# A change to a kernel

A Trainium2 kernel in raw Bass. Each change is traced through the code before it is run; then its result is given, and at the end why.

## The inputs

From the reference program:

~~~python
kernel_name = 'mk_vit_tower_d1_tok_img768_r4_ff21cc'
~~~

The reference program's inputs, by name, type and shape:

~~~text
x: float32 [32, 3, 96, 96]
L0_tok_ln_weight: float32 [3840]
L0_tok_ln_bias: float32 [3840]
L0_tok_proj_weight: float32 [192, 3840]
L0_tok_proj_bias: float32 [192]
L0_attn_time_decay: float32 [192]
L0_attn_time_first: float32 [192]
L0_attn_mix_k: float32 [192]
L0_attn_mix_v: float32 [192]
L0_attn_mix_r: float32 [192]
L0_attn_Wk: float32 [192, 192]
L0_attn_Wv: float32 [192, 192]
L0_attn_Wr: float32 [192, 192]
L0_attn_Wo: float32 [192, 192]
L0_ffn_gate_weight: float32 [16, 192]
L0_ffn_Wg: float32 [16, 768, 192]
L0_ffn_Wu: float32 [16, 768, 192]
L0_ffn_Wd: float32 [16, 192, 768]
L0_ffn_Ws_g: float32 [384, 192]
L0_ffn_Ws_u: float32 [384, 192]
L0_ffn_Ws_d: float32 [192, 384]
~~~

## The kernel

This version passes the check below. Parts that the changes do not touch are left out, as marked.

~~~python
import concourse.bass as bass
from concourse import mybir
from contextlib import ExitStack
B, CH, HW, PATCH = 32, 3, 96, 16
SEG = (HW // PATCH) ** 2
T = B * SEG
C = 192
CB = C - 128
PD = PATCH * PATCH * 5 * CH
WIN = CH * ((PATCH + 2) ** 2 - 4)
KC = 120
NJ = WIN // KC
NT = T // 128
NS = T // SEG + T // SEG // 2
SA = B
HT = T // 2
E, TOPK = 16, 2
CAP = -(-T // E * TOPK)
HC = CAP // 2
F = 4 * C
FM = F // 128
FS = F * 2 // 4
FSM = FS // 128
XSC = 256.0
WSC = 2048.0
XH = 4 * 128 + 2 * E
FD = FM * C
WE = 2 * F + F + FD
WX = 2 * (2 * F + FD) + 2 * F
RING = 4
ROUNDS = 15
LN_EPS = 1e-5
NEG = -1e38
def vit_tower_kernel(nc, xwin, wshift, kconst, proj_b, chan, wattn, gate_t, wshared, wexp_gu, wexp_d, wexp_last, out):
    fp32 = mybir.dt.float32
    f16 = mybir.dt.float16
    bf16 = mybir.dt.bfloat16
    i32 = mybir.dt.int32
    u32 = mybir.dt.uint32
    ALU = mybir.AluOpType
    ACT = mybir.ActivationFunctionType
    AX = mybir.AxisListType
    ds = bass.ds
    ctx = ExitStack()
    with ctx:
        def sb(name, shape, dt=fp32):
            return ctx.enter_context(nc.sbuf_tensor(name, shape, dt))
        def sem(name):
            return ctx.enter_context(nc.semaphore(name))
        xrows = nc.dram_tensor("xrows", (T, XH // 2), i32).ap()
        SL = NS * (SEG + 1)
        R1 = sb("R1", [128, NJ * T + NJ * 5 * C])
        R2 = sb("R2", [128, 5 * SL])
        Xs = R1[0:KC, 0:NJ * T].rearrange("p (j t) -> p j t", j=NJ)
        Ws = R1[0:KC, NJ * T:NJ * T + NJ * 5 * C].rearrange("p (j s c) -> p j s c", j=NJ, s=5)
        Xq = R2[0:KC, 0:2 * T].rearrange("p (b t) -> p b t", b=2)
        sqs = R2[0:KC, 2 * T:3 * T]
        o_lb = 3 * T
        lbp = R2[0:KC, o_lb:o_lb + 10 * C].rearrange("p (b s c) -> p b s c", b=2, s=5)
        lbs = R2[0:KC, o_lb + 10 * C:o_lb + 15 * C].rearrange("p (s c) -> p s c", s=5)
        KCN = sb("KCN", [KC, NJ, 11])
        ones = sb("ones", [128, 128])
        pbr = sb("pbr", [1, C])
        csum = sb("csum", [128, 2, C])
        st = sb("st", [128, 8, NT])
        nmu, ex2, musq, rstd0, rstd1, rstd2, half = (st[:, k, :] for k in range(7))
        bst = sb("bst", [128, NT, 6])
        bag = sb("bag", [128, NT, 2])
        h = sb("h", [128, NT, C])
        xn = sb("xn", [128, NT, C])
        XW = sb("XW", [128, NT * XH // 2], i32)
        Wc = XW[0:KC, 0:NJ * (C + 1)].bitcast(fp32).rearrange("p (j c) -> p j c", j=NJ)
        xr = XW[:].bitcast(f16).rearrange("p (i c) -> p i c", i=NT)
        ident = sb("ident", [128, 128])
        ident16 = sb("ident16", [128, 128], f16)
        chn = sb("chn", [128, 2, 5])
        mix1 = sb("mix1", [128, 2, 3])
        wdec = sb("wdec", [128, 2])
        early = sb("early", [128, 1])
        WA = sb("WA", [128, 8, C])
        WG = sb("WG", [128, 2, E])
        GZ = sb("GZ", [128, 3, 8, 128], f16)
        WGs = sb("WGs", [128, 2, E])
        WGh = sb("WGh", [128, 3, E], f16)
        WS = sb("WS", [128, 2 * (2 * FS + FSM * C) + 2 * FS], f16)
        ring = sb("ring", [128, RING, WX], f16)
        def slot(R, k):
            return R[:, k * SL:(k + 1) * SL].rearrange("p (s t) -> p s t", s=NS)
        def flat(R, k, n=NS * SEG):
            return R[:, k * SL:k * SL + n]
        xt, dx = flat(R2, 0), flat(R2, 1)
        xm = [flat(R2, 2 + m) for m in range(3)]
        kp, mm, cc, aa, bb, vv, bv, er = (slot(R1, k) for k in range(8))
        rf = ring[:].rearrange("p r w -> p (r w)").bitcast(fp32)
        num, den, e1, e2, nn, wp = (slot(rf, k) for k in range(6))
# ... lines 96 to 105 left out
        def carve(n, dt=None):
            a = R1[:, o[0]:o[0] + n]
            o[0] += n
            return a if dt is None else a.bitcast(dt)
# ... lines 110 to 131 left out
        o[0] += 4 * C
        xg = R1[0:HC, o[0]:o[0] + 4 * XH].bitcast(f16).rearrange("p (b h c) -> p b h c", b=4, h=2)
        o[0] += 4 * XH
        xgi = xg.bitcast(i32)
        xgT = R1[:, o[0]:o[0] + 4 * CAP].bitcast(f16).rearrange("p (b k t) -> p b k t", b=2, k=4)
        o[0] += 4 * CAP
        raw = R1[:, o[0]:o[0] + 2 * WE].rearrange("p (b w) -> p b w", b=2)
        o[0] += 2 * WE
        assert o[0] <= NJ * T + NJ * 5 * C
        o_hid = 2 * T + 3 * FSM * 384
        sg = R2[:, o_hid:o_hid + FM * CAP].rearrange("p (m t) -> p m t", m=FM)
        hf = R2[:, o_hid + FM * CAP:o_hid + 2 * FM * CAP].rearrange("p (m t) -> p m t", m=FM)
        hT = R2[:, 0:2 * FM * CAP].bitcast(f16).rearrange("p (b x m t) -> p b x m t", b=2, x=2, m=FM)
        assert o_hid + 2 * FM * CAP <= 5 * SL
        small = sb("small", [128, 40])
        cands = sb("cands", [128, 2, 4], i32)
        flip = sb("flip", [128, 1], i32)
        trial = sb("trial", [128, ROUNDS + 1, 4], i32)
        cnt = sb("cnt", [128, 3], bf16)
        same = sb("same", [128, 128], bf16)
        before = sb("before", [128, 128], bf16)
        samef = sb("samef", [128, 2, 128])
        ids = sb("ids", [HC, 16], f16)
        emask = sb("emask", [128, E])
        amask = sb("amask", [128, 4])
        rmask = sb("rmask", [128, E, 2])
        idx = sb("idx", [HC, 2 * E], u32)
        ps = ctx.enter_context(nc.psum_tensor("ps", [128, 8, 512], fp32))
        s_kc = sem("s_kc")
        s_xw = [sem(f"s_xw{j}") for j in range(NJ)]
        s_ws = [sem(f"s_ws{j}") for j in range(NJ)]
        s_pb = sem("s_pb")
        s_ch = sem("s_ch")
        s_wa = sem("s_wa")
        s_wg = sem("s_wg")
        s_rawS = sem("s_rawS")
        s_raw = {x: [sem(f"s_raw{x}{k}") for k in range(2)] for x in "GDR"}
        s_hi = {x: sem(f"s_hi{x}") for x in "GDR"}
        s_lo = {x: sem(f"s_lo{x}") for x in "GDR"}
        s_shi = sem("s_shi")
        s_slo = sem("s_slo")
        s_xhi = sem("s_xhi")
        s_xlo2 = sem("s_xlo2")
# ... lines 175 to 187 left out
        s_xlo = sem("s_xlo")
        s_gwh = sem("s_gwh")
        s_hs = sem("s_hs")
        s_hhi = sem("s_hhi")
        s_hf = sem("s_hf")
        s_hhi_s = sem("s_hhi_s")
        s_const = sem("s_const")
        s_ones = sem("s_ones")
        s_acc = sem("s_acc")
        s_wc = sem("s_wc")
        s_xq = sem("s_xq")
        s_sq = sem("s_sq")
        s_lbp = sem("s_lbp")
        s_lb = sem("s_lb")
        s_mixp = sem("s_mixp")
        s_mixr = sem("s_mixr")
        s_tok = sem("s_tok")
        s_b = sem("s_b")
        s_var = [sem(f"s_var{k}") for k in range(3)]
        s_rs = [sem(f"s_rs{k}") for k in range(3)]
        s_pl = sem("s_pl")
        s_xn = [sem(f"s_xn{k}") for k in range(2)]
        s_tp = [sem(f"s_tp{k}") for k in range(2)]
        s_xt = [sem(f"s_xt{k}") for k in range(2)]
        s_mix = sem("s_mix")
        s_w = sem("s_w")
        s_pad = sem("s_pad")
# ... lines 215 to 250 left out
        scores = xr[:, :, 512:XH].bitcast(fp32)
        def split_hi(a, w, to, f, d, c0=0, c1=None):
            c1 = 2 * f + d if c1 is None else c1
            return a.activation(to[:, c0:c1], w[:, c0:c1], ACT.Copy, scale=WSC)
        def split_hi_last(a, w, to, f, d, u):
            n, p = 2 * f + d, 64 * u
            return a.activation(to[p:p + 64, 2 * n + f * u:2 * n + f * u + f], w[p:p + 64, n:n + f], ACT.Copy, scale=WSC)
        def split_lo(v, w, to, f, d, c0=0, c1=None):
            n = 2 * f + d
            c1 = n if c1 is None else c1
            return v.scalar_tensor_tensor(to[:, n + c0:n + c1], w[:, c0:c1], WSC, to[:, c0:c1], ALU.mult, ALU.subtract)
        def split_lo_last(v, w, to, f, d, u):
            n, p, q = 2 * f + d, 64 * u, 64 - 64 * u
            c = 2 * n + f * u
            return v.scalar_tensor_tensor(to[q:q + 64, c:c + f], w[p:p + 64, n:n + f], WSC, to[p:p + 64, c:c + f],
                                          ALU.mult, ALU.subtract)
        shared_work = [("hidden", c) for c in range(3)]
# ... lines 268 to 271 left out
        def tokcol(i):
            return i // 2, 256 * (i % 2)
        wexp = {"G": wexp_gu, "D": wexp_d, "R": wexp_last}
        ln_parts = ((0, 4), (4, NT))
        groups = ((0, 0, SA // 2), (0, SA // 2, SA), (1, SA, NS))
        second = (0, 2, 1)
        def transposed_out(copy, j):
            return copy(xt2[:, 2 * (j % 2):2 * (j % 2) + 2, 512 * (j // 2):512 * (j // 2) + 512],
                        ps[:, j, :].bitcast(f16).rearrange("p (k t) -> p k t", k=2))
        def views(s0, s1):
            return (lambda x: x[:, s0:s1, :].rearrange("p s t -> p (s t)"), lambda x: x[:, s0:s1, 1:],
                    lambda x: x[:, s0:s1, 0:SEG])
        def times_ids(eng, k):
            g4 = slice(4 * k, 4 * k + 4)
            eng.tensor_tensor(A1[:, g4, :], A0[:, g4, :], ids[:, g4].unsqueeze(2).to_broadcast([HC, 4, 128]),
                              ALU.mult).then_inc(s_a1[k], 1)
        @block.sync
        def _(sp):
            sp.dma_start(KCN[:], kconst).then_inc(s_kc, 16)
            sp.dma_start(chn[:], chan).then_inc(s_ch, 16)
            for j in range(NJ):
                sp.dma_start(Ws[:, j], wshift[:, j]).then_inc(s_ws[j], 16)
                sp.dma_start(Xs[:, j], xwin[:, j]).then_inc(s_xw[j], 16)
            sp.dma_start(pbr[:], proj_b).then_inc(s_pb, 16)
            sp.dma_start(WA[:], wattn).then_inc(s_wa, 16)
            sp.dma_start(WG[:], gate_t).then_inc(s_wg, 16)
            sp.wait_ge(s_y, 3)
            sp.dma_start(raw[:, 1, 0:3 * FS + FSM * C], wshared).then_inc(s_rawS, 16)
            for b in range(2):
                if b:
                    sp.wait_ge(s_slo, 1)
                for x, (c0, c1) in parts.items():
                    sp.dma_start(raw[:, b, c0:c1], wexp[x][b]).then_inc(s_raw[x][b], 16)
            sp.wait_ge(s_row, 1)
            sp.dma_start(xrows.rearrange("(i p) c -> p i c", p=128), XW[:].rearrange("p (i c) -> p i c", i=NT)).then_inc(s_rowd, 16)
            for n in range(3):
                sp.wait_ge(s_ysh, 3 * (n + 1))
                sp.dma_start(out[384 * n:384 * (n + 1), :].rearrange("(i p) c -> p i c", p=128),
                             h[:, 3 * n:3 * n + 3]).then_inc(s_yd, 16)
            wpair = {x: w.rearrange("(g b) p w -> g b p w", b=2) for x, w in wexp.items()}
            with sp.Fori(1, E // 2) as pair:
                for b in range(2):
                    for x, (c0, c1) in parts.items():
                        sp.wait_ge(s_lo[x], pair * 2 + (b - 1))
                        sp.dma_start(raw[:, b, c0:c1], wpair[x][ds(pair, 1), b].rearrange("a p w -> p (a w)")).then_inc(s_raw[x][b], 16)
        @block.gpsimd
        def _(pool):
            g = nc.gpsimd
            g.memset(half, -0.5)
            g.memset(ones[:], 1.0).then_inc(s_ones, 1)
            g.memset(ident[:], 1.0).then_inc(s_pl, 1)
            g.memset(samef[:], 1.0).then_inc(s_pl, 1)
            g.memset(GZ[:], 0.0).then_inc(s_pl, 1)
            pool.wait_ge(s_pl, 3)
            g.affine_select(out=ident[:], in_=ident[:], compare_op=ALU.is_equal, fill=0.0, base=0,
                            pattern=[[-1, 128]], channel_multiplier=1).then_inc(s_const, 1)
            sv = samef[:, 0, :].rearrange("p (e s) -> p e s", e=E)
            g.affine_select(out=sv, in_=sv, compare_op=ALU.is_ge, fill=0.0, base=0,
                            pattern=[[-8, E], [0, 8]], channel_multiplier=1).then_inc(s_pl, 1)
            pool.wait_ge(s_pl, 4)
            g.affine_select(out=sv, in_=sv, compare_op=ALU.is_ge, fill=0.0, base=7,
                            pattern=[[8, E], [0, 8]], channel_multiplier=-1).then_inc(s_pl, 1)
            pool.wait_ge(s_pl, 5)
# ... lines 335 to 337 left out
            g.tensor_copy(same[:], samef[:, 0, :])
            pool.wait_ge(s_const, 1)
            g.tensor_copy(ident16[:], ident[:])
            g.tensor_copy(before[:], samef[:, 1, :]).then_inc(s_const, 1)
            g.iota(ids[:].rearrange("p (h s) -> p h s", h=2), pattern=[[HC, 2], [CAP, 8]], base=0,
                   channel_multiplier=1, allow_small_or_imprecise_dtypes=True).then_inc(s_const, 1)
            g.memset(trial[:], 0).then_inc(s_const, 1)
            pool.wait_ge(s_const, 4)
            for b in range(ROUNDS):
                for c in range(1, 4):
                    last = g.memset(trial[:, b, c:c + 1], c << (2 * (ROUNDS - 1 - b)))
            last.then_inc(s_const, 1)
            for j in range(NJ):
                pool.wait_ge(s_lbp, j + 1)
                if j == 0:
                    g.tensor_copy(lbs, lbp[:, 0]).then_inc(s_lb, 1)
                else:
                    pool.wait_ge(s_lb, j)
                    g.tensor_tensor(lbs, lbs, lbp[:, j % 2], ALU.add).then_inc(s_lb, 1)
            g.memset(wp[:, :, 1:], 0.0)
            g.memset(wp[:, :, 0], NEG).then_inc(s_pad, 1)
            for k, (v, r) in enumerate(((ex2, rstd0), (bag[:, :, 1], rstd1), (bag[:, :, 1], rstd2))):
                if k == 2:
                    pool.wait_ge(s_gwh, 2)
                    for w in range(3):
                        for s in range(8):
                            last = g.tensor_copy(GZ[:, w, s, :].rearrange("p (e q) -> p e q", e=E)[:, :, s], WGh[:, w, :])
                    last.then_inc(s_gz, 1)
                    for n, k_ in enumerate(second):
                        q, s0, s1 = groups[k_]
                        fl, cur, prev = views(s0, s1)
# ... lines 369 to 379 left out
                for j, (i0, i1) in enumerate(ln_parts):
                    pool.wait_ge(s_var[k], j + 1 if k else 1)
                    g.tensor_scalar(r[:, i0:i1], v[:, i0:i1], LN_EPS, 1.0 if k < 2 else XSC ** -2, ALU.add,
                                    ALU.mult).then_inc(s_pl, 1)
                    pool.wait_ge(s_pl, 7 + 2 * k + j)
# ... lines 385 to 396 left out
                if k == 1:
                    for q, (c0, c1) in enumerate(((0, T), (T, T + HT))):
                        pool.wait_ge(s_mixp, q + 1)
                        g.tensor_tensor(xm[2][:, c0:c1], xm[2][:, c0:c1], xt[:, c0:c1], ALU.add).then_inc(s_mixr, 1)
            for i in range(NT):
                pool.wait_ge(s_xhi, i + 1)
# ... lines 403 to 435 left out
            def gather(e):
                if e >= 4:
                    pool.wait_ge(s_yo, e - 3)
                for hh in range(2):
                    g.indirect_dma_start(xgi[:, e % 4, hh, :], None, xrows,
                                         bass.IndirectOffsetOnAxis(idx[:, 2 * e + hh:2 * e + hh + 1], 0)).then_inc(s_xg[e % 4], 16)
            def scatter(e):
                pool.wait_ge(s_yo, e + 1)
                if e:
                    pool.wait_ge(s_add[0], e * 16)
                    pool.wait_ge(s_add[1], e * 16)
                for hh in range(2):
                    g.indirect_dma_start(out, bass.IndirectOffsetOnAxis(idx[:, 2 * e + hh:2 * e + hh + 1], 0),
                                         yo[:, e % 2, hh, :], None, compute_op=ALU.add).then_inc(s_add[hh], 16)
# ... lines 450 to 455 left out
                    g.tensor_tensor(hT[:, e % 2, 1, 3 * q:3 * q + 3, :], hf[:, 3 * q:3 * q + 3, :],
                                    hT[:, e % 2, 0, 3 * q:3 * q + 3, :], ALU.subtract).then_inc(s_h, 1)
                if e:
                    scatter(e - 1)
                if e + 3 < E:
                    gather(e + 3)
            scatter(E - 1)
            pool.wait_ge(s_add[0], 16 * E)
            pool.wait_ge(s_add[1], 16 * E)
        @block.scalar
        def _(act):
            a = nc.scalar
            for j in range(NJ):
                act.wait_ge(s_xw[j], 16)
                if j >= 2:
                    act.wait_ge(s_sq, j - 1)
                a.activation(Xq[:, j % 2, :], Xs[:, j, :], ACT.Square).then_inc(s_xq, 1)
                if j == 0:
                    act.wait_ge(s_kc, 16)
                act.wait_ge(s_ws[j], 16)
                if j >= 2:
                    act.wait_ge(s_lb, j - 1)
                for s in range(5):
                    last = a.activation(lbp[:, j % 2, s, :], Ws[:, j, s, :], ACT.Copy, scale=KCN[:, j, 5 + s:6 + s])
                last.then_inc(s_lbp, 1)
            act.wait_ge(s_ch, 16)
            a.activation(wdec[:], chn[:, :, 3], ACT.Exp).then_inc(s_w, 1)
            act.wait_ge(s_tp[0], 4)
            a.copy(xt[:, 0:512], ps[:, 0, :])
            a.copy(xt[0:64, T:T + 512], ps[0:64, 3, :])
            act.wait_ge(s_tp[0], 8)
            a.copy(xt[:, 512:1024], ps[:, 1, :])
            a.copy(xt[0:64, T + 512:T + HT], ps[0:64, 4, 0:64])
            a.copy(xt[64:128, T:T + 448], ps[0:64, 4, 64:512])
            act.wait_ge(s_tp[0], 9)
            a.copy(xt[:, 1024:T], ps[:, 2, 0:128]).then_inc(s_xt[0], 1)
            a.copy(xt[64:128, T + 448:T + HT], ps[0:64, 5, 0:128]).then_inc(s_xt[0], 1)
            act.wait_ge(s_mix, 5)
            for q, (c0, c1) in enumerate(((0, T), (T, T + HT))):
                a.activation(xm[2][:, c0:c1], dx[:, c0:c1], ACT.Copy, scale=mix1[:, q, 2:3]).then_inc(s_mixp, 1)
            act.wait_ge(s_pad, 4)
            def region(n):
                return ps[:, n % 8, 0:288].rearrange("p (s t) -> p s t", t=SEG)
            def keys_or_values(x, n0):
                for n in range(n0, n0 + 6):
                    q = n % 6
                    act.wait_ge(s_proj, n + 1)
                    a.copy(x[:, 8 * q:8 * q + 8, 1:SEG + 1], region(n)).then_inc(s_ev, 1)
            def exponentials(k_):
                q, s0, s1 = groups[k_]
                for k, x in enumerate((aa, bb, e1, e2)):
                    act.wait_ge(s_arg, 4 * k_ + k + 1)
                    a.activation(x[:, s0:s1, 1:], x[:, s0:s1, 1:], ACT.Exp).then_inc(s_exp, 1)
# ... lines 509 to 518 left out
            for i in range(NT):
                act.wait_ge(s_xn[1], i + 1)
                a.copy(xr[:, i, 0:C], xn[:, i, :])
                a.copy(xr[:, i, C:256], xn[:, i, 128:C]).then_inc(s_xhi, 1)
            for j in (0, 2):
                act.wait_ge(s_tp[1], 4 * (j // 2 + 1))
                transposed_out(a.copy, j).then_inc(s_xt[1], 1)
            act.wait_ge(s_tp[1], NT)
            a.copy(xt2[:, :, 1024:T], ps[:, 4, 0:256].bitcast(f16).rearrange("p (k t) -> p k t", k=4)).then_inc(s_xt[1], 1)
            act.wait_ge(s_rawS, 16)
            split_hi(a, raw[:, 1, :], WS, FS, FSM * C)
# ... lines 530 to 532 left out
            def first_hi(x):
                c0, c1 = parts[x]
                act.wait_ge(s_raw[x][0], 16)
                a.activation(raw[:, 0, c0:c1], raw[:, 0, c0:c1], ACT.Copy, scale=WSC).then_inc(s_scl, 1)
                act.wait_ge(s_scl, 1 + "RGD".index(x))
                if x == "R":
                    for u in range(2):
                        p, n = 64 * u, 2 * F + FD
                        last = a.copy(ring[p:p + 64, 0, 2 * n + F * u:2 * n + F * u + F], raw[p:p + 64, 0, n:n + F])
                else:
                    last = a.copy(ring[:, 0, c0:c1], raw[:, 0, c0:c1])
                last.then_inc(s_hi[x], 1)
            act.wait_ge(s_sl, 1)
            a.activation(sc, ps[:, 6, 0:CAP], ACT.Exp, scale=-1.0 / (XSC * WSC)).then_inc(s_es, 1)
            act.wait_ge(s_st, 1)
            a.activation(scores, ps[:, 7, 0:NT * E].rearrange("p (i e) -> p i e", i=NT), ACT.Exp,
                         scale=-1.0 / (XSC * WSC)).then_inc(s_est, 1)
            for c in range(3 * FSM):
                n, m = c // FSM, c % FSM
                act.wait_ge(s_gu, c + 1)
                if n:
                    act.wait_ge(s_hs, c + 1 - FSM)
                a.activation(sgs[:, m, :], ps[:, 2 * (c % 2), 0:384], ACT.Silu, scale=1.0 / (XSC * WSC)).then_inc(s_ssg, 1)
                act.wait_ge(s_hs, c + 1)
                if n and m == 0:
                    act.wait_ge(s_dn, 3 * n)
                a.copy(hsT[:, 0, m, :], hsf[:, m, :]).then_inc(s_hhi_s, 1)
            def xg_out(b):
                a.copy(xgT[:, b, :, :], ps[:, 4, 0:2 * CAP].bitcast(f16).rearrange("p (k t) -> p k t", k=4)).then_inc(s_xgs, 1)
            for x in "RGD":
                first_hi(x)
# ... lines 564 to 571 left out
            def gates(g4, k):
# ... lines 573 to 578 left out
                for q in range(2):
                    act.wait_ge(s_eg, 2 * e + q + 1)
                    a.activation(sg[:, 3 * q:3 * q + 3, :], ps[:, q, 0:3 * CAP].rearrange("p (m t) -> p m t", m=3),
                                 ACT.Silu, scale=1.0 / (XSC * WSC)).then_inc(s_sg, 1)
                    if q == 0:
                        if ahead:
                            act.wait_ge(s_raw["R"][b], landed)
                            split_hi_last(a, raw[:, b, :], to, F, FD, 0)
                        if not (static and e < 2):
                            act.wait_ge(s_ed, e - 1)
                    act.wait_ge(s_hf, 2 * e + q + 1)
                    a.copy(hT[:, b, 0, 3 * q:3 * q + 3, :], hf[:, 3 * q:3 * q + 3, :]).then_inc(s_hhi, 1)
                    if q == 0 and ahead:
                        split_hi_last(a, raw[:, b, :], to, F, FD, 1).then_inc(s_hi["R"], 1)
                if not (static and e == E - 1):
                    act.wait_ge(s_xgt, e + 2)
                    xg_out(1 - b)
                if ahead:
                    for x in "GD":
                        act.wait_ge(s_raw[x][b], landed)
                        split_hi(a, raw[:, b, :], to, F, FD, *parts[x]).then_inc(s_hi[x], 1)
            for k in range(4):
                gates(0, k)
            with act.Fori(1, E // 4 - 1) as g4:
                for k in range(4):
                    gates(g4, k)
            for k in range(4):
                gates(E // 4 - 1, k)
        @block.vector
        def _(dve):
            v = nc.vector
            dve.wait_ge(s_kc, 16)
            v.tensor_copy(Wc[:, :, C], KCN[:, :, 10])
            for j in range(NJ):
                dve.wait_ge(s_ws[j], 16)
                v.tensor_scalar(Wc[:, j, 0:C], Ws[:, j, 0, :], KCN[:, j, 0:1], None, ALU.mult).then_inc(s_acc, 1)
                for s in range(1, 5):
                    dve.wait_ge(s_acc, 4 * j + s)
                    v.scalar_tensor_tensor(Wc[:, j, 0:C], Ws[:, j, s, :], KCN[:, j, s:s + 1], Wc[:, j, 0:C],
                                           ALU.mult, ALU.add).then_inc(s_acc if s < 4 else s_wc, 1)
                dve.wait_ge(s_xq, j + 1)
                if j == 0:
                    v.tensor_scalar(sqs, Xq[:, 0, :], KCN[:, 0, 10:11], None, ALU.mult).then_inc(s_sq, 1)
                else:
                    dve.wait_ge(s_sq, j)
                    v.scalar_tensor_tensor(sqs, Xq[:, j % 2, :], KCN[:, j, 10:11], sqs, ALU.mult,
                                           ALU.add).then_inc(s_sq, 1)
            v.memset(small[:], 0.0)
            dve.wait_ge(s_const, 1)
            v.tensor_reduce(emask[:], ident[:].rearrange("p (a e) -> p e a", e=E), AX.X, ALU.add)
            v.tensor_reduce(rmask[:], ident[:].rearrange("p (h a e) -> p e h a", h=2, a=4), AX.X, ALU.add)
            v.tensor_reduce(amask[:], ident[:].rearrange("p (h a e) -> p a h e", h=2, a=4), AX.XY, ALU.add).then_inc(s_mask, 1)
            dve.wait_ge(s_tok, 1)
            v.tensor_scalar(nmu[:, 0:8].rearrange("p (a b) -> p a b", b=2),
                            ps[:, 0:4, :].rearrange("p a (b c) -> p a b c", b=2)[:, :, :, C], -1.0 / PD, None, ALU.mult)
            v.tensor_scalar(nmu[:, 8:9], ps[:, 4, C:C + 1], -1.0 / PD, None, ALU.mult).then_inc(s_b, 1)
            v.tensor_copy(csum[:, 0, :], ps[:, 5, 0:C]).then_inc(s_b, 1)
            dve.wait_ge(s_b, 2)
            v.tensor_tensor(musq, nmu, nmu, ALU.mult).then_inc(s_b, 1)
            for i in range(NT):
                b, c = tokcol(i)
                if i == 5:
                    dve.wait_ge(s_tok, 2)
                    dve.wait_ge(s_b, 3)
                    v.scalar_tensor_tensor(ex2, ps[:, 6, 0:NT], 1.0 / PD, musq, ALU.mult, ALU.subtract).then_inc(s_var[0], 1)
                v.scalar_tensor_tensor(h[:, i, :], csum[:, 0, :], nmu[:, i:i + 1], ps[:, b, c:c + C],
                                       ALU.mult, ALU.add).then_inc(s_b, 1)
            dve.wait_ge(s_tok, 3)
            v.tensor_copy(csum[:, 1, :], ps[:, 7, 0:C]).then_inc(s_b, 1)
            dve.wait_ge(s_b, 4 + NT)
            def tile_stats(k, i):
                v.bn_stats(bst[:, i, :], h[:, i, :]).then_inc(s_bn, 1)
            def aggregate(k, i0, i1):
                for i in range(i0, i1):
                    dve.wait_ge(s_bn, NT * (k - 1) + i + 1)
                    last = v.bn_aggr(bag[:, i, :], bst[:, i, :])
                last.then_inc(s_var[k], 1)
            def normalise(k, r, j):
                dve.wait_ge(s_rs[k], j + 1)
                dve.wait_ge(s_var[k], j + 1)
                for i in range(*ln_parts[j]):
                    v.tensor_scalar(xn[:, i, 0:C], h[:, i, :], bag[:, i, 0:1], r[:, i:i + 1],
                                    ALU.subtract, ALU.mult).then_inc(s_xn[k - 1], 1)
            for j, (i0, i1) in enumerate(ln_parts):
                dve.wait_ge(s_rs[0], j + 1)
                for i in range(i0, i1):
                    v.scalar_tensor_tensor(h[:, i, :], h[:, i, :], rstd0[:, i:i + 1], csum[:, 1, :],
                                           ALU.mult, ALU.add).then_inc(s_b, 1)
                for i in range(i0, i1):
                    dve.wait_ge(s_b, 5 + NT + i)
                    tile_stats(1, i)
                aggregate(1, i0, i1)
# ... lines 671 to 694 left out
            def step(ins):
                u[0] += 1
                ins.then_inc(s_v, 1)
                dve.wait_ge(s_v, u[0])
            dve.wait_ge(s_pad, 4)
            for n, (q, s0, s1) in enumerate(groups):
# ... lines 701 to 704 left out
                step(v.scalar_tensor_tensor(cur(nn), cur(kp), chn[:, q, 4:5], prev(mm), ALU.add, ALU.subtract))
                v.tensor_scalar(cur(aa), cur(cc), 0.0, None, ALU.min).then_inc(s_arg, 1)
                v.tensor_scalar(cur(bb), cur(cc), -1.0, 0.0, ALU.mult, ALU.min).then_inc(s_arg, 1)
                v.tensor_scalar(cur(e1), cur(nn), -1.0, 0.0, ALU.mult, ALU.min).then_inc(s_arg, 1)
                v.tensor_scalar(cur(e2), cur(nn), 0.0, None, ALU.min).then_inc(s_arg, 1)
            for n, k_ in enumerate(second):
                q, s0, s1 = groups[k_]
# ... lines 712 to 730 left out
            for i0, i1 in ln_parts:
                for i in range(i0, i1):
                    dve.wait_ge(s_at, min(NT, i // 2 * 2 + 2))
                    v.tensor_tensor(h[:, i, :], h[:, i, :], ps[:, i // 2, 256 * (i % 2):256 * (i % 2) + C],
                                    ALU.add).then_inc(s_res, 1)
# ... lines 736 to 754 left out
            def expert_lo(x, e, slot_, b):
                dve.wait_ge(s_hi[x], e + 1)
                if isinstance(e, int) and e == 1:
                    dve.wait_ge(s_lo[x], 1)
                if x == "R":
                    split_lo_last(v, raw[:, b, :], ring[:, slot_, :], F, FD, 0)
                    last = split_lo_last(v, raw[:, b, :], ring[:, slot_, :], F, FD, 1)
                else:
                    last = split_lo(v, raw[:, b, :], ring[:, slot_, :], F, FD, *parts[x])
                last.then_inc(s_lo[x], 1)
            r = [0]
            def rs(ins):
                r[0] += 1
                ins.then_inc(s_r, 1)
                dve.wait_ge(s_r, r[0])
# ... lines 770 to 775 left out
            def count(b):
                for c, to in enumerate((scr, gt, eq)):
                    last = v.tensor_scalar(to, sc, cands[:, b % 2, c + 1:c + 2].bitcast(fp32), None, ALU.is_ge, ALU.add,
                                           accum_out=cnt[:, c:c + 1])
                last.then_inc(s_cnt, 1)
            def decide(b):
                dve.wait_ge(s_tot, b + 1)
                rs(v.tensor_scalar(small[:, 4:7], ps[:, 7, 256:259], CAP - 0.5, None, ALU.is_ge, ALU.add,
                                   accum_out=small[:, 7:8]))
                rs(v.tensor_scalar(flip[:], small[:, 7:8], float(1 << (2 * (ROUNDS - 1 - b))), None, ALU.mult))
                rs(v.scalar_tensor_tensor(cands[:, (b + 1) % 2, :], trial[:, b + 1, :], flip[:, 0:1],
                                          cands[:, b % 2, 0:1].to_broadcast([128, 4]), ALU.bitwise_xor, ALU.bitwise_xor))
            def shared_up(c):
                n, m = c // FSM, c % FSM
                dve.wait_ge(s_ssg, c + 1)
                if n:
                    dve.wait_ge(s_sh, c + 1 - FSM)
                v.scalar_tensor_tensor(hsf[:, m, :], ps[:, 2 * (c % 2) + 1, 0:384], 1.0 / WSC, sgs[:, m, :],
                                       ALU.mult, ALU.mult).then_inc(s_hs, 1)
            def shared_out(i):
                dve.wait_ge(s_dn, i + 1)
                v.scalar_tensor_tensor(h[:, i, :], ps[:, 4 + i % 2, 0:C], 1.0 / (XSC * WSC), h[:, i, :],
                                       ALU.mult, ALU.add).then_inc(s_ysh, 1)
            def rank_above():
                thr = cands[:, ROUNDS % 2, 0:1].bitcast(fp32)
                v.tensor_scalar(gt, sc, thr, None, ALU.is_gt, ALU.add, accum_out=cnt[:, 0:1])
                v.tensor_scalar(eq, sc, thr, None, ALU.is_equal, ALU.add, accum_out=cnt[:, 1:2]).then_inc(s_cnt, 1)
                dve.wait_ge(s_cnt, ROUNDS + 1)
                rs(v.tensor_tensor_scan(cum, zc, eq, 0.0, ALU.mult, ALU.add))
            def rank_chosen():
                dve.wait_ge(s_rp, 1)
                v.tensor_scalar(small[:, 0:1], ps[:, 7, 260:261], -1.0, float(CAP), ALU.mult, ALU.add)
                rs(v.tensor_copy(small[:, 1:2], ps[:, 7, 261:262]))
                rs(v.tensor_scalar(cum, cum, small[:, 1:2], small[:, 0:1], ALU.add, ALU.is_le))
                rs(v.tensor_tensor(eq, eq, cum, ALU.mult))
                rs(v.tensor_tensor(gt, gt, eq, ALU.add))
                rs(v.tensor_tensor_scan(cum, zc, gt, 0.0, ALU.mult, ALU.add))
                v.tensor_copy(cnt[:, 0:1], cum[:, CAP - 1:CAP]).then_inc(s_cnt, 1)
            def place():
                dve.wait_ge(s_rp, 2)
                rs(v.tensor_copy(small[:, 2:3], ps[:, 7, 262:263]))
                rs(v.scalar_tensor_tensor(slt, cum, small[:, 2:3], gt, ALU.add, ALU.mult))
                rs(v.tensor_scalar(ai, slt, 1.0 / 18, -9.5 / 18, ALU.mult, ALU.add))
                rs(v.tensor_copy(af, ai))
                v.scalar_tensor_tensor(bf, af, -18.0, slt, ALU.mult, ALU.add).then_inc(s_cnt, 1)
# ... lines 821 to 859 left out
            v.tensor_tensor(Lr.rearrange("p (a b) -> p a b", a=4), L1.unsqueeze(1).to_broadcast([128, 4, 18]),
                            amask[:].unsqueeze(2).to_broadcast([128, 4, 18]), ALU.mult).then_inc(s_cnt, 1)
            dve.wait_ge(s_rp, 5)
            v.tensor_copy(idx[:], ps[0:HC, 7, 320:320 + 2 * E]).then_inc(s_idx, 1)
            def outputs(g4, k):
                e = g4 * 4 + k
                dve.wait_ge(s_ed, e + 1)
                if not (isinstance(g4, int) and e < 2):
                    dve.wait_ge(s_add[0], (e - 1) * 16)
                    dve.wait_ge(s_add[1], (e - 1) * 16)
                for hh in range(2):
                    last = v.tensor_scalar(yo[:, k % 2, hh, :], ps[0:HC, 5 + k % 2, 256 * hh:256 * hh + C],
                                           xg[:, k, hh, 512:XH].bitcast(fp32)[:, ds(e, 1)], 1.0 / (XSC * WSC),
                                           ALU.mult, ALU.mult)
                last.then_inc(s_yo, 1)
            def hidden(g4, k):
# ... lines 876 to 880 left out
                for q in range(2):
                    dve.wait_ge(s_sg, 2 * e + q + 1)
                    dve.wait_ge(s_eu, 2 * e + q + 1)
                    if not (isinstance(g4, int) and e == 0):
                        dve.wait_ge(s_h, 2 * e + q - 1)
                    v.scalar_tensor_tensor(hf[:, 3 * q:3 * q + 3, :], ps[:, 2 + q, 0:3 * CAP].rearrange("p (m t) -> p m t", m=3),
# ... lines 887 to 889 left out
            def group(g4):
                for k in range(4):
                    hidden(g4, k)
                    if not (isinstance(g4, int) and g4 == 0 and k == 0):
                        outputs(g4 if k else g4 - 1, (k + 3) % 4)
            group(0)
            with dve.Fori(1, E // 4 - 1) as g4:
                group(g4)
            group(E // 4 - 1)
            outputs(E // 4 - 1, 3)
        @block.tensor
        def _(pe):
            t = nc.tensor
            pe.wait_ge(s_kc, 16)
            pe.wait_ge(s_ones, 1)
            for j in range(NJ):
                pe.wait_ge(s_ws[j], 16)
                pe.wait_ge(s_xw[j], 16)
                pe.wait_ge(s_wc, j + 1)
                t.matmul(ps[:, 5, 0:C], ones[0:KC, :], Wc[:, j, 0:C], start=(j == 0), stop=(j == NJ - 1),
                         skip_group_check=True)
                for i in range(NT):
                    b, c = tokcol(i)
                    last = t.matmul(ps[:, b, c:c + C + 1], Xs[:, j, 128 * i:128 * i + 128], Wc[:, j, :],
                                    start=(j == 0 and c == 0), stop=(j == NJ - 1), skip_group_check=True)
            last.then_inc(s_tok, 1)
            pe.wait_ge(s_sq, NJ)
            for i in range(NT):
                last = t.matmul(ps[:, 6, i:i + 1], sqs[:, 128 * i:128 * i + 128], ones[0:KC, 0:1],
                                start=(i == 0), stop=(i == NT - 1), skip_group_check=True)
            last.then_inc(s_tok, 1)
            pe.wait_ge(s_lb, NJ)
            for s in range(5):
                t.matmul(ps[:, 7, 0:C], ones[0:KC, :], lbs[:, s, :], start=(s == 0), stop=False)
            pe.wait_ge(s_pb, 16)
            t.matmul(ps[:, 7, 0:C], ones[0:1, :], pbr[0:1, :], start=False, stop=True).then_inc(s_tok, 1)
            for i in range(NT):
                if i == 0:
                    pe.wait_ge(s_const, 1)
                pe.wait_ge(s_xn[0], i + 1)
                t.transpose(ps[:, i // 4, 128 * (i % 4):128 * (i % 4) + 128], xn[:, i, 0:128], ident[:])
                last = t.transpose(ps[0:64, 3 + i // 4, 128 * (i % 4):128 * (i % 4) + 128], xn[:, i, 128:C], ident[:])
                last.then_inc(s_tp[0], 1)
            pe.wait_ge(s_wa, 16)
            pe.wait_ge(s_xt[0], 2)
            for n in range(0, 18, 2):
                m, q = n // 6, n % 6
                if n >= 8:
                    pe.wait_ge(s_ev, n - 6)
                if m < 2:
                    pe.wait_ge(s_mix, 5 + 2 * (m + 1))
                else:
                    pe.wait_ge(s_mixr, 2)
                low, high = ps[:, n % 8, 0:288], ps[:, n % 8 + 1, 0:288]
                if q < 4:
                    hf = q // 2
                    for k, o_ in enumerate((low, high)):
                        c = 288 * (q + k)
                        t.matmul(o_, WA[:, m, 0:128], xm[m][:, c:c + 288], start=True, stop=False)
                    for k, o_ in enumerate((low, high)):
                        t.matmul(o_, WA[64 * hf:64 * hf + 64, 4 + m, 0:128],
                                 xm[m][64 * hf:64 * hf + 64, T + 288 * k:T + 288 * k + 288],
                                 start=False, stop=True).then_inc(s_proj, 1)
                else:
                    for k, o_ in enumerate((low, high)):
# ... lines 955 to 962 left out
            pe.wait_ge(s_ev, 18)
            def main_channels(i, first):
                b, c = tokcol(i)
                return t.matmul(ps[:, b, c:c + C], yA[:, 128 * i:128 * i + 128], WA[:, 3, :],
                                start=(first and c == 0), stop=not first, skip_group_check=True)
# ... lines 968 to 982 left out
            for i in range(whole, NT):
                main_channels(i, False).then_inc(s_at, 1)
            pe.wait_ge(s_const, 2)
            for i in range(NT):
# ... lines 987 to 996 left out
            for s in range(8):
                pe.wait_ge(s_xt[1], (CAP * (s + 1) - 1) // 512 + 1)
                pe.wait_ge(s_xt2, min(2, (CAP * (s + 1) - 1) // 512 + 1))
                for x, (w, k) in enumerate(terms):
                    last = t.matmul(ps[:, 6, 0:CAP], GZ[:, w, s, :], xt2[:, k, CAP * s:CAP * s + CAP],
# ... lines 1002 to 1010 left out
            def split_product(o_, W, f, d, w, m, x):
                n = 2 * f + d
                hi = f * w + 128 * m
                last_ch = 2 * n + f * w + 128 * m
                for y, (c, k) in enumerate(((hi, 0), (n + hi, 0), (hi, 2), (last_ch, 1), (last_ch, 3))):
                    last = t.matmul(o_, W[:, c:c + 128], x[k], start=(y == 0), stop=(y == 4))
                return last
            def total(b):
                pe.wait_ge(s_cnt, b + 1)
                t.matmul(ps[:, 7, 256:259], same[:], cnt[:, 0:3], start=True, stop=True).then_inc(s_tot, 1)
            def above():
                pe.wait_ge(s_cnt, ROUNDS + 1)
                t.matmul(ps[:, 7, 260:261], same[:], cnt[:, 0:1], start=True, stop=True)
                t.matmul(ps[:, 7, 261:262], before[:], cnt[:, 1:2], start=True, stop=True).then_inc(s_rp, 1)
            for b, (kind, i) in enumerate(shared_work):
                if b == ROUNDS:
# ... lines 1027 to 1048 left out
                if b == ROUNDS:
                    pe.wait_ge(s_cnt, ROUNDS + 2)
                    t.matmul(ps[:, 7, 262:263], before[:], cnt[:, 0:1], start=True, stop=True).then_inc(s_rp, 1)
            pe.wait_ge(s_cnt, ROUNDS + 3)
            for d, x in enumerate((af, bf)):
# ... lines 1054 to 1065 left out
            t.matmul(ps[0:HC, 7, 320:320 + 2 * E], Lr, rmask[:].rearrange("p e h -> p (e h)"), start=True,
                     stop=True).then_inc(s_rp, 1)
            def xg_in(k):
                for hh in range(2):
                    for x in range(4):
                        o_ = ps[:, 4, HC * x + HC // 2 * hh:HC * x + HC // 2 * hh + HC // 2]
                        last = t.transpose(o_.bitcast(f16), xg[:, k, hh, 128 * x:128 * x + 128], ident16[0:HC, 0:HC])
                last.then_inc(s_xgt, 1)
            def up(g4, k):
# ... lines 1075 to 1079 left out
                for q in range(2):
                    if not (isinstance(g4, int) and e == 0):
                        pe.wait_ge(s_hf, 2 * e + q - 1)
                    for w in range(2):
                        for m in range(3 * q, 3 * q + 3):
                            o_ = ps[:, 2 * w + q, CAP * (m - 3 * q):CAP * (m - 3 * q) + CAP]
                            last = split_product(o_, ring[:, k, :], F, FD, w, m, [xgT[:, b, x, :] for x in range(4)])
                        last.then_inc(s_eg if w == 0 else s_eu, 1)
                if not (isinstance(g4, int) and e == E - 1):
                    pe.wait_ge(s_xg[(k + 1) % 4], g4 * 32 + 32 * ((k + 1) // 4 + 1))
# ... lines 1090 to 1104 left out
            def group(g4):
                for k in range(4):
                    up(g4, k)
                    if not (isinstance(g4, int) and g4 == 0 and k == 0):
                        down(g4 if k else g4 - 1, (k + 3) % 4)
# ... lines 1110 to 1116 left out
def kernel(**inputs):
# ... lines 1118 to 1131 left out
    xwin = win.reshape(T, NJ, KC).transpose(2, 1, 0)
    places = ((1, 1), (1, 0), (1, 2), (0, 1), (2, 1))
    def in_window(a):
        w = a.reshape(PATCH, PATCH, 5, CH, -1)
        full = _np.zeros((5, CH, W2, W2, w.shape[-1]), a.dtype)
        for s, (r, c) in enumerate(places):
            full[s, :, r:r + PATCH, c:c + PATCH] = w[:, :, s].transpose(2, 0, 1, 3)
        return full[:, pc, pr, pw].reshape(5, NJ, KC, -1).transpose(2, 1, 0, 3)
    wshift = in_window(src["L0_tok_proj_weight"].T)
# ... lines 1141 to 1153 left out
    def ffn(g, u, d):
        g, u, d = (_np.swapaxes(x, -1, -2) for x in (g, u, d))
        d = d.reshape(d.shape[:-2] + (-1, 128, C))
        d = _np.swapaxes(d, -3, -2).reshape(d.shape[:-3] + (128, -1))
        low = _np.concatenate([g[..., 128:, :], u[..., 128:, :]], axis=-2)
        return _np.concatenate([g[..., :128, :], u[..., :128, :], d, low], axis=-1)
# ... lines 1160 to 1166 left out
    for name, a in given.items():
        a = _np.ascontiguousarray(a)
        arrays[f"in_{name}"] = a
        args.append(nc.dram_tensor(f"in_{name}", a.shape, _mybir.dt.from_np(a.dtype), kind="ExternalInput").ap())
    args.append(nc.dram_tensor("out_h", (T, C), _mybir.dt.float32, kind="ExternalOutput").ap())
# ... lines 1172 to 1175 left out
~~~

## The check

Each version is built for the chip and then run in the instruction-level simulator with its race detector on. The run must end, and the outputs must be finite and agree with the reference within bounds. A version can fail by a data race, a semaphore race, a deadlock, NaN or inf, wrong values, a read of memory that it has not written, or a refusal by the build. The simulator fills memory that was never written with NaN and refuses most reads of bytes that still belong to an earlier tile.

## Change 1, to the kernel above

~~~diff
--- before.py
+++ after.py
@@ -29,6 +29,7 @@
 WX = 2 * (2 * F + FD) + 2 * F
 RING = 4
 ROUNDS = 15
+PIECE = 1024
 LN_EPS = 1e-5
 NEG = -1e38
 def vit_tower_kernel(nc, xwin, wshift, kconst, proj_b, chan, wattn, gate_t, wshared, wexp_gu, wexp_d, wexp_last, out):
@@ -55,13 +56,12 @@
         Ws = R1[0:KC, NJ * T:NJ * T + NJ * 5 * C].rearrange("p (j s c) -> p j s c", j=NJ, s=5)
         Xq = R2[0:KC, 0:2 * T].rearrange("p (b t) -> p b t", b=2)
         sqs = R2[0:KC, 2 * T:3 * T]
-        o_lb = 3 * T
-        lbp = R2[0:KC, o_lb:o_lb + 10 * C].rearrange("p (b s c) -> p b s c", b=2, s=5)
-        lbs = R2[0:KC, o_lb + 10 * C:o_lb + 15 * C].rearrange("p (s c) -> p s c", s=5)
         KCN = sb("KCN", [KC, NJ, 11])
         ones = sb("ones", [128, 128])
         pbr = sb("pbr", [1, C])
         csum = sb("csum", [128, 2, C])
+        first = sb("first", [128, 128])
+        bsum = sb("bsum", [128, C])
         st = sb("st", [128, 8, NT])
         nmu, ex2, musq, rstd0, rstd1, rstd2, half = (st[:, k, :] for k in range(7))
         bst = sb("bst", [128, NT, 6])
@@ -158,8 +158,10 @@
         idx = sb("idx", [HC, 2 * E], u32)
         ps = ctx.enter_context(nc.psum_tensor("ps", [128, 8, 512], fp32))
         s_kc = sem("s_kc")
-        s_xw = [sem(f"s_xw{j}") for j in range(NJ)]
-        s_ws = [sem(f"s_ws{j}") for j in range(NJ)]
+        xpieces = -(-NJ * T // PIECE)
+        wpieces = -(-NJ * 5 * C // PIECE)
+        s_xw = [sem(f"s_xw{k}") for k in range(xpieces)]
+        s_ws = [sem(f"s_ws{k}") for k in range(wpieces)]
         s_pb = sem("s_pb")
         s_ch = sem("s_ch")
         s_wa = sem("s_wa")
@@ -197,8 +199,10 @@
         s_wc = sem("s_wc")
         s_xq = sem("s_xq")
         s_sq = sem("s_sq")
-        s_lbp = sem("s_lbp")
+        s_wf = sem("s_wf")
+        s_first = sem("s_first")
         s_lb = sem("s_lb")
+        s_bs = sem("s_bs")
         s_mixp = sem("s_mixp")
         s_mixr = sem("s_mixr")
         s_tok = sem("s_tok")
@@ -285,13 +289,22 @@
             g4 = slice(4 * k, 4 * k + 4)
             eng.tensor_tensor(A1[:, g4, :], A0[:, g4, :], ids[:, g4].unsqueeze(2).to_broadcast([HC, 4, 128]),
                               ALU.mult).then_inc(s_a1[k], 1)
+        def x_pieces(j):
+            return range(0 if j == 0 else -(-j * T // PIECE), -(-(j + 1) * T // PIECE))
+        def w_pieces(j):
+            return range(0 if j == 0 else -(-j * 5 * C // PIECE), -(-(j + 1) * 5 * C // PIECE))
         @block.sync
         def _(sp):
             sp.dma_start(KCN[:], kconst).then_inc(s_kc, 16)
             sp.dma_start(chn[:], chan).then_inc(s_ch, 16)
-            for j in range(NJ):
-                sp.dma_start(Ws[:, j], wshift[:, j]).then_inc(s_ws[j], 16)
-                sp.dma_start(Xs[:, j], xwin[:, j]).then_inc(s_xw[j], 16)
+            xf, wf = xwin.rearrange("p j t -> p (j t)"), wshift.rearrange("p j s c -> p (j s c)")
+            for k in range(max(xpieces, wpieces)):
+                if k < wpieces:
+                    c0, c1 = PIECE * k, min(PIECE * k + PIECE, NJ * 5 * C)
+                    sp.dma_start(R1[0:KC, NJ * T + c0:NJ * T + c1], wf[:, c0:c1]).then_inc(s_ws[k], 16)
+                if k < xpieces:
+                    c0, c1 = PIECE * k, min(PIECE * k + PIECE, NJ * T)
+                    sp.dma_start(R1[0:KC, c0:c1], xf[:, c0:c1]).then_inc(s_xw[k], 16)
             sp.dma_start(pbr[:], proj_b).then_inc(s_pb, 16)
             sp.dma_start(WA[:], wattn).then_inc(s_wa, 16)
             sp.dma_start(WG[:], gate_t).then_inc(s_wg, 16)
@@ -347,13 +360,6 @@
                 for c in range(1, 4):
                     last = g.memset(trial[:, b, c:c + 1], c << (2 * (ROUNDS - 1 - b)))
             last.then_inc(s_const, 1)
-            for j in range(NJ):
-                pool.wait_ge(s_lbp, j + 1)
-                if j == 0:
-                    g.tensor_copy(lbs, lbp[:, 0]).then_inc(s_lb, 1)
-                else:
-                    pool.wait_ge(s_lb, j)
-                    g.tensor_tensor(lbs, lbs, lbp[:, j % 2], ALU.add).then_inc(s_lb, 1)
             g.memset(wp[:, :, 1:], 0.0)
             g.memset(wp[:, :, 0], NEG).then_inc(s_pad, 1)
             for k, (v, r) in enumerate(((ex2, rstd0), (bag[:, :, 1], rstd1), (bag[:, :, 1], rstd2))):
@@ -465,19 +471,22 @@
         @block.scalar
         def _(act):
             a = nc.scalar
+            act.wait_ge(s_kc, 16)
+            def first_shift(j):
+                for k in w_pieces(j):
+                    act.wait_ge(s_ws[k], 16)
+                a.activation(Wc[:, j, 0:C], Ws[:, j, 0, :], ACT.Copy, scale=KCN[:, j, 0:1]).then_inc(s_wf, 1)
+            first_shift(0)
             for j in range(NJ):
-                act.wait_ge(s_xw[j], 16)
+                if j + 1 < NJ:
+                    first_shift(j + 1)
+                for k in x_pieces(j):
+                    act.wait_ge(s_xw[k], 16)
                 if j >= 2:
                     act.wait_ge(s_sq, j - 1)
                 a.activation(Xq[:, j % 2, :], Xs[:, j, :], ACT.Square).then_inc(s_xq, 1)
-                if j == 0:
-                    act.wait_ge(s_kc, 16)
-                act.wait_ge(s_ws[j], 16)
-                if j >= 2:
-                    act.wait_ge(s_lb, j - 1)
-                for s in range(5):
-                    last = a.activation(lbp[:, j % 2, s, :], Ws[:, j, s, :], ACT.Copy, scale=KCN[:, j, 5 + s:6 + s])
-                last.then_inc(s_lbp, 1)
+            act.wait_ge(s_lb, 1)
+            a.copy(bsum[:], ps[:, 7, 0:C]).then_inc(s_bs, 1)
             act.wait_ge(s_ch, 16)
             a.activation(wdec[:], chn[:, :, 3], ACT.Exp).then_inc(s_w, 1)
             act.wait_ge(s_tp[0], 4)
@@ -607,15 +616,23 @@
         @block.vector
         def _(dve):
             v = nc.vector
+            v.memset(first[:], 0.0).then_inc(s_first, 1)
+            dve.wait_ge(s_first, 1)
+            for gq in range(4):
+                last = v.memset(first[32 * gq:32 * gq + 1, :], 1.0)
+            last.then_inc(s_first, 1)
             dve.wait_ge(s_kc, 16)
             v.tensor_copy(Wc[:, :, C], KCN[:, :, 10])
-            for j in range(NJ):
-                dve.wait_ge(s_ws[j], 16)
-                v.tensor_scalar(Wc[:, j, 0:C], Ws[:, j, 0, :], KCN[:, j, 0:1], None, ALU.mult).then_inc(s_acc, 1)
+            def shifts(j):
+                dve.wait_ge(s_wf, j + 1)
                 for s in range(1, 5):
-                    dve.wait_ge(s_acc, 4 * j + s)
+                    if s > 1:
+                        dve.wait_ge(s_acc, 3 * j + s - 1)
                     v.scalar_tensor_tensor(Wc[:, j, 0:C], Ws[:, j, s, :], KCN[:, j, s:s + 1], Wc[:, j, 0:C],
                                            ALU.mult, ALU.add).then_inc(s_acc if s < 4 else s_wc, 1)
+            shifts(0)
+            for j in range(NJ - 1):
+                shifts(j + 1)
                 dve.wait_ge(s_xq, j + 1)
                 if j == 0:
                     v.tensor_scalar(sqs, Xq[:, 0, :], KCN[:, 0, 10:11], None, ALU.mult).then_inc(s_sq, 1)
@@ -644,7 +661,7 @@
                 v.scalar_tensor_tensor(h[:, i, :], csum[:, 0, :], nmu[:, i:i + 1], ps[:, b, c:c + C],
                                        ALU.mult, ALU.add).then_inc(s_b, 1)
             dve.wait_ge(s_tok, 3)
-            v.tensor_copy(csum[:, 1, :], ps[:, 7, 0:C]).then_inc(s_b, 1)
+            v.tensor_copy(csum[:, 1, :], ps[:, 7, 256:256 + C]).then_inc(s_b, 1)
             dve.wait_ge(s_b, 4 + NT)
             def tile_stats(k, i):
                 v.bn_stats(bst[:, i, :], h[:, i, :]).then_inc(s_bn, 1)
@@ -902,27 +919,41 @@
             t = nc.tensor
             pe.wait_ge(s_kc, 16)
             pe.wait_ge(s_ones, 1)
+            def squares(lhs, col, begin):
+                for i in range(NT):
+                    last = t.matmul(ps[:, 6, i:i + 1], lhs[:, 128 * i:128 * i + 128], col, start=(begin and i == 0),
+                                    stop=not begin, skip_group_check=True)
+                return last
             for j in range(NJ):
-                pe.wait_ge(s_ws[j], 16)
-                pe.wait_ge(s_xw[j], 16)
+                for k in w_pieces(j):
+                    pe.wait_ge(s_ws[k], 16)
+                for s in range(5):
+                    n = 5 * j + s
+                    gq = n % 4
+                    last = t.matmul(ps[32 * gq:32 * gq + 32, 7, 0:C], KCN[:, j, 5 + s:6 + s].to_broadcast([KC, 32]),
+                                    Ws[:, j, s, :], start=(n < 4), stop=(n >= 5 * NJ - 4), skip_group_check=True)
+                if j == NJ - 1:
+                    last.then_inc(s_lb, 1)
                 pe.wait_ge(s_wc, j + 1)
                 t.matmul(ps[:, 5, 0:C], ones[0:KC, :], Wc[:, j, 0:C], start=(j == 0), stop=(j == NJ - 1),
                          skip_group_check=True)
+                if j == NJ - 1:
+                    pe.wait_ge(s_sq, NJ - 1)
+                    squares(sqs, ones[0:KC, 0:1], True)
+                for k in x_pieces(j):
+                    pe.wait_ge(s_xw[k], 16)
                 for i in range(NT):
                     b, c = tokcol(i)
                     last = t.matmul(ps[:, b, c:c + C + 1], Xs[:, j, 128 * i:128 * i + 128], Wc[:, j, :],
                                     start=(j == 0 and c == 0), stop=(j == NJ - 1), skip_group_check=True)
             last.then_inc(s_tok, 1)
-            pe.wait_ge(s_sq, NJ)
-            for i in range(NT):
-                last = t.matmul(ps[:, 6, i:i + 1], sqs[:, 128 * i:128 * i + 128], ones[0:KC, 0:1],
-                                start=(i == 0), stop=(i == NT - 1), skip_group_check=True)
-            last.then_inc(s_tok, 1)
-            pe.wait_ge(s_lb, NJ)
-            for s in range(5):
-                t.matmul(ps[:, 7, 0:C], ones[0:KC, :], lbs[:, s, :], start=(s == 0), stop=False)
+            pe.wait_ge(s_xq, NJ)
+            squares(Xq[:, (NJ - 1) % 2, :], KCN[:, NJ - 1, 10:11], False).then_inc(s_tok, 1)
+            pe.wait_ge(s_bs, 1)
+            pe.wait_ge(s_first, 2)
+            t.matmul(ps[:, 7, 256:256 + C], first[:], bsum[:], start=True, stop=False)
             pe.wait_ge(s_pb, 16)
-            t.matmul(ps[:, 7, 0:C], ones[0:1, :], pbr[0:1, :], start=False, stop=True).then_inc(s_tok, 1)
+            t.matmul(ps[:, 7, 256:256 + C], ones[0:1, :], pbr[0:1, :], start=False, stop=True).then_inc(s_tok, 1)
             for i in range(NT):
                 if i == 0:
                     pe.wait_ge(s_const, 1)
~~~

### Trace

1. Diff in order.
   - Constants and views: `PIECE = 1024`; `lbp`/`lbs` removed; `first` and `bsum` added.
   - Semaphores: `s_xw` and `s_ws` are now per piece; `s_lbp` is gone; `s_wf`, `s_first`, `s_bs` are new.
   - Sync: loads R1 in pieces.
   - Pool: loses the `lbs` sums.
   - ACT: writes the first product into `Wc`, squares into `Xq`, copies bank 7 to `bsum`.
   - DVE: builds `first`, does shifts 1 to 4, sums seven squares; `csum[:, 1]` moves to bank 7 columns 256 up.
   - PE: bias products by quadrant in bank 7, two-part squares in bank 6, final sum in bank 7.

2. Pieces. T=1152, C=192, NJ=8, KC=120. X has 9216 columns, so 9 pieces; W has 7680, so 8, the last covering 7168 to 7680. Python reads `-j * T // PIECE` as floor(-jT/1024), so the outer minus gives a ceiling. `x_pieces(0)`={0,1} covers 0..2048, and 1152 are needed. `x_pieces(1)`={2} reaches 3072 against 2304. `x_pieces(4)` runs from ceil(4608/1024)=5 to ceil(5760/1024)=6, so {5}, reaching 6144. `x_pieces(7)`={8} reaches 9216. `w_pieces(0)`={0} covers 1024 against 960; `w_pieces(6)`={6} reaches 7168 against 6720; `w_pieces(7)`={7}. A chunk's lower piece was awaited for the previous chunk on the same queue. ACT and PE run both sequences in order. The destinations `R1[0:KC, c0:c1]` and `NJ * T + c0` are exactly the flat `Xs` and `Ws`.

3. Does DVE read `Ws` too early, having no `s_ws` wait? `shifts(j)` has `dve.wait_ge(s_wf, j + 1)`. ACT increments that after awaiting every piece through chunk j. The order is carried by ACT.

4. `Wc` counts. The ACT write of `Wc[:, j, 0:C]` is read by shift 1 after `s_wf`. Shifts 1, 2, 3 increment `s_acc`, three per chunk; for j=0 the waits are 1, 2, 3, for j=4 they are 13, 14, 15, and for j=7 they are 22, 23, 24. Shift 4 increments `s_wc`, reaching 8. Each read of an earlier DVE result has a wait, which the Trainium skill's VectorE page demands even on one engine. DVE's `Wc[:, :, C]` touches element 192 of each 193 while ACT touches 0..191: disjoint bytes. PE needs that column and gets it before an `s_wc` increment from a later DVE instruction on the strict FIFO.

5. Squares. ACT chunk j≥2 waits for `s_sq` j-1; at j=7 this is 6, and DVE's sixth sum (j=5) was the last reader of half 1. DVE's loop covers j=0..6, leaving `s_sq`=7 and `sqs` with seven terms. Shifts called are 0, then 1..7: all eight. PE waits for 7, then multiplies `sqs` by ones. Chunk 7 sits in `Xq[:, 1]`; PE waits for `s_xq` 8 and multiplies it by `KCN[:, 7, 10:11]`, the missing weighted term.

6. Do bank 6 flags keep that sum? The first call sets start only at i=0, clearing the bank; columns 1 to 8 find clear bits and overwrite. The second call has no start, so each column accumulates. `s_tok` becomes 2 only after it, and `ex2` waits for 2.

7. Bias products. n=5j+s runs 0..39, gq=n%4, ten products per quadrant. Start falls on n=0..3, one per quadrant; stop on 36..39. Could quadrant 1's start erase quadrant 0? The zero region is the bank times the quadrants written, as the Trainium skill's PSUM page states, so it does not. Output starts 0/32/64/96 with M=32 are legal column tiles. The stationary operand is `KCN[...]` broadcast with step 0 to 32 columns, K=120, fp32; the moving operand has the same 120 partitions and N=192. `s_kc` was awaited.

8. Value of the bias. Each row of quadrant q holds the sum over its n of KCN weight times Ws, over 120 partitions. `first` has ones in rows 0, 32, 64, 96, so `first.T @ bsum` adds the four partials once each in every output row. That equals the old `lbs` sum over j, s and partitions; `pbr` is added next. All 128 rows of `bsum` are written, so no NaN meets a zero weight.

9. `first` itself: the zero memset increments to 1 and is awaited; four one-partition memsets at quadrant starts follow, and the last increments to 2. PE waits for 2. The four are in order on DVE, so the last completion covers them.

10. Bank 7 ordering. n=39 increments `s_lb`; TensorE products complete in program order, so one increment covers all quadrants. While ACT copies bank 7, PE uses banks 5, 6 and 0 to 4. PE writes columns 256..447 only after `s_bs` 1, when ACT has finished. Its start clears bits, no longer needed for columns 0..191. DVE reads 256..447 after `s_tok` 3. DVE reads of banks 0 to 5 after `s_tok` 1 run beside PE in banks 6 and 7.

11. Is there a cycle? ACT gives `s_wf` for j+1 before squares j; DVE needs exactly that. PE gives `s_lb` at j=7 needing `s_wc` up to 7 and pieces. ACT's `s_lb` wait comes after all eight squares, and PE's `s_bs` after that. PE's `s_sq` 7 needs `s_xq` 7, given earlier. No loop closes.

12. Waits removed with the Pool block: `s_lbp` and `s_lb`. Pool's next printed writes are to `wp` in `ring`, not R1 or R2. Its next step waits for `s_var[0]`, hence `s_tok` 2, by which point PE, ACT and DVE reads of `Xs`, `Ws`, `Xq`, `sqs` are over. ACT's `xt` writes over `Xq` wait for `s_tp[0]`, behind PE's squares. Pool lines 385 to 396 are left out, yet fall after that wait.

13. Space. The printed `sb` calls sum as follows, in bytes per partition. R1 67584, R2 35520, ring 55296, XW 9792, h and xn 13824, WA 6144, GZ 6144, WS 6912 make 201216. The smaller ones, KCN through `early` excluding those, are 4588; WG/WGs/WGh 352; `small` through `idx` 2362. The total is 208518. Adding 512+768 gives 209798, under about 212,800, with about 3,000 to spare apart from padding and any left-out allocation. Semaphores grow by three net.

14. Names: `first` is shadowed only by the parameter of `main_channels`. `squares`, `shifts`, `xf`, `wf` meet no printed conflict.

15. Weighing. No printed fault was found. The riskiest new access is the bank 7 reuse at columns 256 up, closed by `pe.wait_ge(s_bs, 1)`; next are the column-tiled products with a step-0 stationary operand, on which some builder doubt stays, and the modest space margin. The forecast is a pass.

Verdict before the run: it passes the check (chance of passing: 84 in 100).

### Result

The version passed the check. It also gave the right result on a Trainium2 chip.

## Why change 1 passed

A near version failed with a data race:

~~~text
RaceCondition: Serialization hazard (Pool instruction with Q7 core 0 writing SBUF partitions 32-47 then Pool instruction with Q7 core 2 writing SBUF partitions 32-47): the earlier instruction is Pool instruction #9 and engine Pool is only synchronized with Pool instructions through #7 when the current instruction issues; two Q7 cores both reading, or both writing, the same 16 SBUF partitions at the same time can corrupt data and hang the Pool engine (seen on trn2 hardware). Make the Pool engine wait for the earlier instruction's completion before it issues the current one.
Earlier instruction:
[cut]
~~~

From that version to this one:

~~~diff
--- before.py
+++ after.py
@@ -333,9 +333,4 @@
             g.memset(half, -0.5)
             g.memset(ones[:], 1.0).then_inc(s_ones, 1)
-            g.memset(first[:], 0.0).then_inc(s_first, 1)
-            pool.wait_ge(s_first, 1)
-            for gq in range(4):
-                last = g.memset(first[32 * gq:32 * gq + 1, :], 1.0)
-            last.then_inc(s_first, 1)
             g.memset(ident[:], 1.0).then_inc(s_pl, 1)
             g.memset(samef[:], 1.0).then_inc(s_pl, 1)
@@ -622,4 +617,9 @@
         def _(dve):
             v = nc.vector
+            v.memset(first[:], 0.0).then_inc(s_first, 1)
+            dve.wait_ge(s_first, 1)
+            for gq in range(4):
+                last = v.memset(first[32 * gq:32 * gq + 1, :], 1.0)
+            last.then_inc(s_first, 1)
             dve.wait_ge(s_kc, 16)
             v.tensor_copy(Wc[:, :, C], KCN[:, :, 10])
~~~

The risky place is the one-row writes that build `first`, and the row that follows them. In the near version Pool ran `g.memset(first[32 * gq:32 * gq + 1, :], 1.0)` and then, with no wait, `g.memset(ident[:], 1.0)`.

The message states the rule: a later Pool instruction may not have a different Q7 core write the same 16 partitions until Pool has waited for the earlier one. Cores count from the operand's start partition, so the row write at partition 32 is done by core 0, while a 128-partition memset gives partitions 32-47 to core 2. `pool.wait_ge(s_first, 1)` covered only the zero fill. Instruction #9 is likely the `gq = 1` memset, two after that fill as #7, and the later one likely the `ident` memset; the cut text does not name them.

Here `v.memset(first[32 * gq:32 * gq + 1, :], 1.0)` runs on VectorE, which has no Q7 cores. The remaining neighbours on Pool, `half`, `ones`, `ident`, `samef` and `GZ`, all start at partition 0 and keep one core map. On VectorE `dve.wait_ge(s_first, 1)` orders the fill before the rows, and PE reads after `pe.wait_ge(s_first, 2)`. Elsewhere `pe.wait_ge(s_bs, 1)` keeps the bank 7 rewrite behind ACT's read, as the PSUM page requires by bank and quadrant.

The trace in hindsight. The forecast was right. Step 9 settled `first` by VectorE's waits, and step 10 settled bank 7 through `s_bs`. The trace did not remark that building `first` on Pool would have met the core rule, which this version avoids. The space sum recounts to 209798 bytes, about 3,000 under about 212,800. The pass settles the builder doubt in step 15 about the step-0 stationary operand and the space margin; the chip run gave the right result too. Step 12 left lines 385 to 396 unseen and step 13 any left-out allocation.

To carry over. When a change adds Pool instructions on partition slices that do not start at 0, compare each with its Pool neighbours by Q7 core counted from the start partition, and look for a Pool wait wherever different cores write the same 16 partitions, even if the tensors differ.
